# A change to a kernel

A Trainium2 kernel in raw Bass. Each change is traced through the code before it is run; then its result is given, and at the end why.

## The reference

~~~python
import numpy as np
import jax
import jax.numpy as jnp
def _softmax(x, axis=-1):
    return jax.nn.softmax(x, axis=axis)
def _gelu(x):
    return jax.nn.gelu(x, approximate=True)
def _silu(x):
    return jax.nn.silu(x)
def _sigmoid(x):
    return jax.nn.sigmoid(x)
def _layernorm(x, axis=-1, eps=1e-05):
    m = jnp.mean(x, axis=axis, keepdims=True)
    v = jnp.var(x, axis=axis, keepdims=True)
    return (x - m) / jnp.sqrt(v + eps)
def _scatter_add(tgt, idx, src, axis=0):
    return tgt.at[idx].add(src)
def _segment_sum(src, seg, n):
    return jax.ops.segment_sum(src, seg, n)
kernel_name = 'mk_cond_resid_d1_seqx_r2_4806c4'
def setup_inputs(seed: int=0):
    np.random.seed(seed)
    _w = jnp.asarray
    def _rec_inputs():
        import jax
        import jax.numpy as jnp
        _rk = jax.random.key(seed)
        x = 0.000341 + 1 * jax.random.normal(jax.random.fold_in(_rk, 1), (4, 1024, 512), jnp.float32)
        _lenS = 1024 - jax.random.randint(jax.random.fold_in(_rk, 7), (4,), 0, max(1, 1024 // 4) + 1, jnp.int32)
        _lenS2 = 1024 - jax.random.randint(jax.random.fold_in(_rk, 8), (4,), 0, max(1, 1024 // 4) + 1, jnp.int32)
        cond_512 = -0.003599 + 1.01223 * jax.random.normal(jax.random.fold_in(_rk, 11), (4, 256), jnp.float32)
        return (x, cond_512)
    x, cond_512 = _rec_inputs()
    def _L0_cond_setup():
        import jax, jax.numpy as jnp
        import numpy as np
        B, L, D = (8, 1024, 512)
        key = jax.random.key(seed)
        k0, k1, k2, k3 = jax.random.split(key, 4)
        hidden0 = jax.random.normal(k0, (B, D // 2), dtype=jnp.float32)
        hidden1 = jax.random.normal(k1, (B, D // 2), dtype=jnp.float32)
        x = jax.random.normal(k2, (B, L, D), dtype=jnp.float32)
        W = jax.random.normal(k3, (3 * D, D), dtype=jnp.float32) * (1.0 / np.sqrt(3 * D))
        b = jnp.zeros((D,), dtype=jnp.float32)
        return {'hidden0': hidden0, 'hidden1': hidden1, 'x': x, 'W': W, 'b': b}
    _L0_cond_all = _L0_cond_setup()
    _L0_cond_in = {k: v for k, v in _L0_cond_all.items() if k in ('W', 'b')}
    del _L0_cond_all
    return {'x': x, 'cond_512': cond_512, 'L0_cond_W': _L0_cond_in['W'], 'L0_cond_b': _L0_cond_in['b']}
def reference(x, cond_512, L0_cond_W, L0_cond_b):
    import jax
    import jax.numpy as jnp
    def _L0_cond_ref(hidden0, hidden1, x, W, b):
        import jax, jax.numpy as jnp
        import numpy as np
        B, L, D = (8, 1024, 512)
        hidden = jnp.concatenate([hidden0, hidden1], axis=-1)
        x_mean = jnp.mean(x, axis=1, keepdims=True)
        ones_L = jnp.ones((1, L, 1), dtype=x.dtype)
        fused = jnp.concatenate([x, x_mean * ones_L, hidden[:, None, :] * ones_L], axis=-1)
        relation = jax.nn.relu(jnp.einsum('bld,do->blo', fused, W) + b)
        return relation
    x = x + _L0_cond_ref(cond_512, cond_512, x, L0_cond_W, L0_cond_b)
    return x
_drawn_inputs = setup_inputs
def setup_inputs(seed=0):
    import zlib
    import numpy as np
    out = dict(_drawn_inputs(seed))
    spreads = {'L0_cond_b': (0.0, 0.1)}
    factors = {}
    for name, (base, spread) in spreads.items():
        noise = np.random.default_rng([zlib.crc32(name.encode()), seed]).standard_normal(out[name].shape)
        drawn = base * np.exp(spread * noise) if base else spread * noise
        out[name] = jnp.asarray(drawn.astype(out[name].dtype))
    for name, factor in factors.items():
        out[name] = (out[name] * factor).astype(out[name].dtype)
    return out
~~~

## The kernel

This version passes the check below. Lines that stand in the diff are not repeated here, as marked.

~~~python
from contextlib import ExitStack
import concourse.bass as bass
from concourse import mybir
F32 = mybir.dt.float32
F32R = mybir.dt.float32r
BF16 = mybir.dt.bfloat16
ALU = mybir.AluOpType
ACT = mybir.ActivationFunctionType
P = 128
Q = 32
NQ = P // Q
ORDER = (0, 2, 1, 3)
LOW, HIGH = (0, 1), (2, 3)
NL = 512
HL = NL // 2
LB = NL // Q
XT_BANKS = 2
Y_BANKS = 4
# ... lines 19 to 25 stand in the diff
    NK = D // P
    H = L // NL
    G = B * H
    CK = C // P
# ... lines 30 to 44 stand in the diff
    x_rows = x.rearrange("b (h r p) o -> (b h) p r o", h=H, p=P)
    out_rows = out.rearrange("b (h r p) o -> (b h) p r o", h=H, p=P)
# ... lines 47 to 52 stand in the diff
    def as_tiles(rows):
        return rows.rearrange("p t (j m) -> p t j m", j=NQ)
    with ExitStack() as ctx:
        def sb(name, shape, dt=F32):
            return ctx.enter_context(nc.sbuf_tensor(name, shape, dt))
        def psum(name, shape):
# ... lines 59 to 65 stand in the diff
        w2x = sb("w2x", [P, D])
        ones = sb("ones", [P, Q])
        w1h = sb("w1h", [P, NK, NK, P], F32R)
        w1l = sb("w1l", [P, NK, NK, P], F32R)
        xh = sb("xh", [P, SLOTS, NK, NL], F32R)
        xl = sb("xl", [P, SLOTS, NK, NL], F32R)
        relu_t = sb("relu_t", [P, RELU_RING, NL])
        back = sb("back", [P, BACK_RING, LB, Q])
# ... lines 74 to 87 stand in the diff
        ps_xt = psum("ps_xt", [P, XT_BANKS, NL])
# ... lines 89 to 102 stand in the diff
        mean_done, bias_summed, bias_ready = sem("mean_done"), sem("bias_summed"), sem("bias_ready")
        xt_ready, xh_ready, xl_ready = sem("xt_ready"), sem("xh_ready"), sem("xl_ready")
        y_ready, y_saved, relu_done = sem("y_ready"), sem("y_saved"), sem("relu_done")
        turned_back, added, late_added = sem("turned_back"), sem("added"), sem("late_added")
        last_x_landed = sem("last_x_landed")
        bias_stored, last_bias_landed = sem("bias_stored"), sem("last_bias_landed")
# ... lines 109 to 122 stand in the diff
        def load_w2(eng, quadrants):
# ... lines 124 to 140 stand in the diff
            load_x(sp, 1, ORDER)
            load_x(sp, 2, ORDER)
            load_w2(sp, ORDER)
# ... lines 144 to 149 stand in the diff
                load_x(sp, g, ORDER)
# ... lines 151 to 258 stand in the diff
            nc.scalar.activation(two_rows_r[:], two_rows[:], ACT.Copy).then_inc(rows_ready, 1)
            act.wait_ge(last_bias_landed, 16)
            nc.scalar.activation(last_hl[:], last_bias[:, D // 2:D], ACT.Copy).then_inc(last_hi_ready, 1)
# ... lines 262 to 283 stand in the diff
                    dve.wait_ge(added, n + 1 - BACK_RING)
                nc.vector.transpose(back[:, n % BACK_RING], relu_t[:, n % RELU_RING].rearrange("p (lb om) -> p lb om", om=Q)
# ... lines 286 to 292 stand in the diff
                    dve.wait_ge(mean_done, b)
                    dve.wait_ge(w2x_step, NK * b)
                nc.vector.tensor_tensor(bsum[:], xsum[:, H * b + 1], xsum[:, H * b + 2], ALU.add).then_inc(bsum_ready, 1)
                dve.wait_ge(bsum_ready, b + 1)
                nc.vector.tensor_scalar(w2x[:], w2[:, 0], bsum[:, 0:1], None, ALU.mult).then_inc(w2x_step, 1)
                for k in range(1, NK):
                    dve.wait_ge(w2x_step, NK * b + k)
                    nc.vector.scalar_tensor_tensor(out=w2x[:], in0=w2[:, k], scalar=bsum[:, k:k + 1], in1=w2x[:],
                                                   op0=ALU.mult, op1=ALU.add).then_inc(w2x_step, 1)
            def last_rows(step, r, y, cols):
                biased = relu_t[:, NK + r, cols]
                dve.wait_ge(y_ready, NK * LAST + step)
                nc.vector.tensor_tensor(biased, y, last_bias[:, cols], ALU.add).then_inc(last_biased, 1)
                dve.wait_ge(last_biased, step)
                nc.vector.scalar_tensor_tensor(out=last_x[:, r, cols], in0=biased, scalar=0.0, in1=last_x[:, r, cols],
# ... lines 308 to 320 stand in the diff
                    if n + 1 < end and not early:
                        turn_x(n + 1)
            nc.vector.memset(warm[:], 0.0).then_inc(warm_zeroed, 1)
            nc.vector.memset(ones[:], 1.0).then_inc(ones_set, 1)
            nc.vector.memset(two_rows[:], 0.0).then_inc(rows_zeroed, 1)
# ... lines 326 to 333 stand in the diff
            turn_and_split(pieces_to(1), pieces_to(H))
            turn_x(pieces_to(H))
            turn_and_split(pieces_to(H), pieces_to(H + 1))
            mean_terms(0)
            n_x = pieces_to(H + 1)
            turn_x(n_x)
            turn_and_split(n_x, n_x + NK)
            dve.wait_ge(const_summed, 1)
            dve.wait_ge(b_landed, 16 * NQ)
            nc.vector.tensor_tensor(const_row[:], ps_const[:, 0:P], b_row[:], ALU.add).then_inc(const_ready, 1)
            dve.wait_ge(const_ready, 1)
# ... lines 345 to 372 stand in the diff
                if r == NR - 2:
                    low = slice(P // 2, P)
                    dve.wait_ge(last_hi_ready, 1)
                    nc.vector.tensor_tensor(last_hl[low], last_bias[low, D // 2:D], last_hl[low], ALU.subtract).then_inc(last_hl_ready, 1)
                last_rows(r + 1, r, ps_y[:, r].rearrange("p (t j m) -> p j t m", t=NK, j=NQ), slice(0, D))
            last_rows(NR, NR - 1, ps_y[:, NR - 1, 0:D // 2], slice(0, D // 2))
            dve.wait_ge(y_ready, NK * LAST + NR + 1)
            rest = last_x[:, NR - 1, D // 2:D]
            nc.vector.scalar_tensor_tensor(out=rest, in0=ps_y[:, 0, 0:D // 2], scalar=0.0, in1=rest,
                                           op0=ALU.max, op1=ALU.add).then_inc(last_added, 1)
        @block.tensor
        def _(pe):
# ... lines 385 to 396 stand in the diff
                        pe.wait_ge(xl_ready, pieces_to(g) + k + 1)
                    last = product(slot, k, t)
                last.then_inc(y_ready, 1)
            def mean_bias(b):
                pe.wait_ge(w2x_step, NK * b + NK)
# ... lines 402 to 437 stand in the diff
            def const_product():
                pe.wait_ge(cond_spread, 1)
                pe.wait_ge(w3_landed, 16 * 2)
                for r in range(2):
                    for k in range(CK):
                        for j in range(NQ):
                            last = nc.tensor.matmul(ps_const[Q * j:Q * j + Q, 0:P], cond_t[:, k], w3[:, r, k, P * j:P * j + P],
# ... lines 445 to 451 stand in the diff
                    elif t == 1 and k == NK // 2:
                        const_product()
                        mean_bias(0)
                    last = product(H % SLOTS, k, t)
                last.then_inc(y_ready, 1)
# ... lines 457 to 472 stand in the diff
                nc.tensor.matmul(y, xh[:, slot, k, rows], cols_h, start=start, stop=False, skip_group_check=True)
# ... lines 474 to 480 stand in the diff
                    last = last_product(ps_y[:, r], k, r, w1h[:, k], w1l[:, k], k == 0, k == NK - 1)
# ... lines 482 to 488 stand in the diff
                if half == 1:
                    pe.wait_ge(rows_ready, 1)
                    pe.wait_ge(last_hl_ready, 1)
                    nc.tensor.matmul(y, two_rows_r[:], last_hl[:], start=True, stop=False, skip_group_check=True)
                for k in range(NK):
                    js = slice(half * NQ // 2, (half + 1) * NQ // 2)
                    cols_h = w1h[:, k].rearrange("p t (j m) -> p j t m", j=NQ)[:, js]
                    cols_l = w1l[:, k].rearrange("p t (j m) -> p j t m", j=NQ)[:, js]
                    last = last_product(y, k, NR - 1, cols_h, cols_l, k == 0 and half == 0, k == NK - 1)
                last.then_inc(y_ready, 1)
_INS = ['x', 'cond_512', 'L0_cond_W', 'L0_cond_b']
_OUTS = [((4, 1024, 512), 'float32')]
def kernel(**inputs):
    import numpy as _np
    import concourse.bacc as _bacc
    from concourse import mybir as _mybir
    from concourse.bass_utils import run_bass_kernel_spmd as _run
    nc = _bacc.Bacc("TRN2", target_bir_lowering=False, num_devices=1)
    arrays, args = {}, []
    for name in _INS:
        a = _np.ascontiguousarray(inputs[name])
        arrays[f"in_{name}_dram"] = a
        args.append(nc.dram_tensor(f"in_{name}_dram", a.shape, _mybir.dt.from_np(a.dtype), kind="ExternalInput").ap())
    for i, (shape, dtype) in enumerate(_OUTS):
        dt = _mybir.dt.from_np(_np.dtype(dtype))
        args.append(nc.dram_tensor(f"out_{i}_dram", shape, dt, kind="ExternalOutput").ap())
    build(nc, *args)
    r = _run(nc, [arrays], core_ids=[0])
    return r.results[0]["out_0_dram"]
~~~

## The check

Each version is built for the chip and then run in the instruction-level simulator with its race detector on. The run must end, and the outputs must be finite and agree with the reference within bounds. A version can fail by a data race, a semaphore race, a deadlock, NaN or inf, wrong values, a read of memory that it has not written, or a refusal by the build. The simulator fills memory that was never written with NaN and refuses most reads of bytes that still belong to an earlier tile.

## Change 1, to the kernel above

~~~diff
--- before.py
+++ after.py
@@ -19,7 +19,8 @@
 SLOTS = 4
 RELU_RING = 8
 BACK_RING = 4
-WARM = 14
+WARM = 5
+WARM_2 = 3
 def build(nc, x, cond, w, bvec, out):
     B, L, D = x.shape
     C = cond.shape[1]
@@ -30,15 +31,15 @@
     LAST = G - 1
     assert D == NK * P and D == NQ * NK * Q and H == 2 and w.shape == (3 * D, D) and 2 * C == D
     assert B == 4 and NK % XT_BANKS == 0 and NK == Y_BANKS == BACK_RING and RELU_RING == H * NK
-    pieces = [(0, l, HL, k) for l in (0, HL) for k in range(NK)]
-    pieces += [(g, 0, NL, k) for g in range(1, G) for k in range(NK)]
+    pieces = [(g, k) for g in range(1, G) for k in range(NK)]
     def pieces_to(g):
-        return NK * g + NK * (g > 0 if isinstance(g, int) else 1)
-    tiles = [(g, t) for g in range(LAST) for t in range(NK)]
+        return NK * (g - 1)
+    tiles = [(g, t) for g in range(1, LAST) for t in range(NK)]
     DVE_ADDS = 2
-    SAVED = H * NK
-    def steps_of_x(n, ahead):
-        return 1 if SLOTS <= n // NK + ahead < G else 0
+    SAVED = NK
+    def steps_of_x(g, ahead):
+        return 1 if SLOTS <= g + ahead < G else 0
+    DVE_T = NK // 2
     xv = x.rearrange("b (h lb lm) (j e) -> (b h) j lm lb e", h=H, lm=Q, j=NQ)
     ov = out.rearrange("b (h lb lm) (j e) -> (b h) j lm lb e", h=H, lm=Q, j=NQ)
     NR = NL // P
@@ -47,6 +48,7 @@
     wv = w[0:2 * D, :].rearrange("(s j k m) o -> s j m k o", s=2, j=NQ, m=Q)
     w3v = w[2 * D:3 * D, :].rearrange("(r p k) o -> r p k o", r=2, k=CK)
     cv = cond.rearrange("b (j e) -> j b e", j=NQ)
+    first_line = nc.dram_tensor("first_line", [D], F32).ap()
     bias_line = nc.dram_tensor("bias_line", [D], F32).ap()
     def by_tile(rows):
         return rows.rearrange("p (j t m) -> p t j m", j=NQ, t=NK)
@@ -59,7 +61,9 @@
             return ctx.enter_context(nc.psum_tensor(name, shape, F32))
         def sem(name):
             return ctx.enter_context(nc.semaphore(name))
-        xa = sb("xa", [P, G, LB, P])
+        xa = sb("xa", [P, G - 1, LB, P])
+        x0 = sb("x0", [P, NR, D])
+        unit = sb("unit", [P, P])
         w1 = sb("w1", [P, NK, D])
         w2 = sb("w2", [P, NK, D])
         w3 = sb("w3", [P, 2, CK, D])
@@ -74,14 +78,16 @@
         cond_c = sb("cond_c", [P, Q, CK])
         cond_t = sb("cond_t", [P, CK, Q])
         b_row = sb("b_row", [P, P])
+        x0sum = sb("x0sum", [P, NR, NK])
         xsum = sb("xsum", [P, G + 1, NK])
         bsum = sb("bsum", [P, NK])
+        first_bias = sb("first_bias", [P, D])
         last_bias = sb("last_bias", [P, D])
         two_rows = sb("two_rows", [P, P])
         two_rows_r = sb("two_rows_r", [P, P], F32R)
         last_hl = sb("last_hl", [P, D // 2], F32R)
         const_row = sb("const_row", [P, P])
-        bias_row = sb("bias_row", [P, P])
+        bias_row = sb("bias_row", [P, B, P])
         bias = sb("bias", [P, B, NK, Q])
         warm = sb("warm", [P, NL], BF16)
         act_warm = sb("act_warm", [P, 1])
@@ -89,14 +95,19 @@
         ps_y = psum("ps_y", [P, Y_BANKS, NL])
         ps_const = psum("ps_const", [P, NL])
         ps_mean = psum("ps_mean", [P, NL])
-        x0_landed = [sem(f"x0_landed{h}") for h in range(2)]
+        x0_landed = [sem(f"x0_landed{r}") for r in range(NR)]
         x_landed = [sem(f"x_landed{g}") for g in range(G)]
         w1_landed = [sem(f"w1_landed{k}") for k in range(NK - 1)]
         w2_landed, w3_landed = sem("w2_landed"), sem("w3_landed")
         cond_landed, b_landed = sem("cond_landed"), sem("b_landed")
         stored = sem("stored")
         warm_zeroed, cond_zeroed, ones_set = sem("warm_zeroed"), sem("cond_zeroed"), sem("ones_set")
-        w1h_ready, w1l_ready = sem("w1h_ready"), sem("w1l_ready")
+        w1h_ready, w1h_rest_ready, w1l_ready = sem("w1h_ready"), sem("w1h_rest_ready"), sem("w1l_ready")
+        unit_filled, unit_ready = sem("unit_filled"), sem("unit_ready")
+        x0_ordered = sem("x0_ordered")
+        x0t_ready, x0h_ready, x0l_ready, x0_summed = sem("x0t_ready"), sem("x0h_ready"), sem("x0l_ready"), sem("x0_summed")
+        first_stored, first_bias_landed = sem("first_stored"), sem("first_bias_landed")
+        first_biased, first_added = sem("first_biased"), sem("first_added")
         cond_spread, const_summed, const_ready = sem("cond_spread"), sem("const_summed"), sem("const_ready")
         halves_summed, bsum_ready = sem("halves_summed"), sem("bsum_ready")
         w2x_step = sem("w2x_step")
@@ -109,14 +120,12 @@
         last_biased, last_added = sem("last_biased"), sem("last_added")
         rows_zeroed, rows_set, rows_ready = sem("rows_zeroed"), sem("rows_set"), sem("rows_ready")
         last_hi_ready, last_hl_ready = sem("last_hi_ready"), sem("last_hl_ready")
-        def load_x0(eng, half, quadrants):
-            lbs = slice(half * LB // 2, (half + 1) * LB // 2)
-            for j in quadrants:
-                eng.dma_start(xa[Q * j:Q * j + Q, 0, lbs], xv[0, j, :, lbs]).then_inc(x0_landed[half], 16)
+        def load_x0(eng, r, first=0, end=P):
+            eng.dma_start(x0[first:end, r], x_rows[0, first:end, r]).then_inc(x0_landed[r], 16)
         def load_x(eng, g, quadrants):
             for l in range(0, LB, LB // H):
                 for j in quadrants:
-                    eng.dma_start(xa[Q * j:Q * j + Q, g, l:l + LB // H], xv[g, j, :, l:l + LB // H]).then_inc(x_landed[g], 16)
+                    eng.dma_start(xa[Q * j:Q * j + Q, g - 1, l:l + LB // H], xv[g, j, :, l:l + LB // H]).then_inc(x_landed[g], 16)
         def load_w1(eng, first, end, quadrants):
             for j in quadrants:
                 eng.dma_start(w1[Q * j:Q * j + Q, first:end], wv[0, j, :, first:end]).then_inc(w1_landed[first], 16)
@@ -124,17 +133,28 @@
             for j in quadrants:
                 eng.dma_start(w2[Q * j:Q * j + Q], wv[1, j]).then_inc(w2_landed, 16)
         last_x = w3[:].rearrange("p r k o -> p (r k) o")
+        y0 = w1
+        def x0_part(r, all_k=False):
+            return 1 if r == 0 and not all_k else r + 2
+        def turned_x0(r, ks=slice(0, NK)):
+            bank = ps_const[:] if r == 0 and ks.stop == 1 else ps_xt[:, r % XT_BANKS]
+            return bank.rearrange("p (k l) -> p k l", k=NK)[:, ks]
+        x0_blocks = w3[:].rearrange("p r k o -> p (r k) o")
+        def by_block(rows):
+            return rows.rearrange("p (j k m) -> p k j m", j=NQ, k=NK)
         def store_last(eng, r, cols, added_steps):
             eng.wait_ge(last_added, added_steps)
             eng.dma_start(out_rows[LAST, :, r, cols], last_x[:, r, cols]).then_inc(stored, 16)
         block = ctx.enter_context(nc.Block())
         @block.sync
         def _(sp):
-            load_x0(sp, 0, LOW)
+            load_x0(sp, 0, 0, P // 2)
             load_w1(sp, 0, 1, LOW)
+            load_x0(sp, 1, 0, P // 2)
             load_w1(sp, 1, 2, LOW)
-            load_w1(sp, 2, NK, LOW)
-            load_x0(sp, 1, LOW)
+            load_x0(sp, 2)
+            load_w1(sp, 2, NK, ORDER)
+            load_x0(sp, 3)
             sp.wait_ge(cond_zeroed, 1)
             for j in range(NQ):
                 sp.dma_start(cond_c[Q * j:Q * j + B], cv[j].rearrange("b (m k) -> b m k", k=CK)).then_inc(cond_landed, 16)
@@ -144,6 +164,7 @@
             for j in range(NQ):
                 sp.dma_start(b_row[Q * j:Q * j + Q], bvec[P * j:P * j + P].partition_broadcast(Q)).then_inc(b_landed, 16)
             load_x(sp, 3, ORDER)
+            sp.wait_ge(x0t_ready, NR + 1)
             for r in range(2):
                 sp.dma_start(w3[:, r], w3v[r]).then_inc(w3_landed, 16)
             for g in range(SLOTS, G):
@@ -151,108 +172,139 @@
             sp.wait_ge(const_summed, 1)
             for r in range(NR):
                 sp.dma_start(last_x[:, r], x_rows[LAST, :, r]).then_inc(last_x_landed, 16)
-            for g in range(LAST):
+            for g in range(1, LAST):
                 if g == LAST - 2:
                     sp.wait_ge(bias_summed, B)
                     for j in range(NQ):
-                        sp.dma_start(bias_line[P * j:P * j + P], bias_row[Q * j + B - 1]).then_inc(bias_stored, 16)
+                        sp.dma_start(bias_line[P * j:P * j + P], bias_row[Q * j + B - 1, B - 1]).then_inc(bias_stored, 16)
                     sp.wait_ge(bias_stored, 16 * NQ)
                     sp.dma_start(last_bias[:], bias_line.partition_broadcast(P)).then_inc(last_bias_landed, 16)
                 if g < LAST - 1:
-                    sp.wait_ge(added, NK * (g + 1))
+                    sp.wait_ge(added, NK * g)
                 else:
-                    sp.wait_ge(added, NK * LAST - DVE_ADDS)
+                    sp.wait_ge(added, NK * (LAST - 1) - DVE_ADDS)
                     sp.wait_ge(late_added, DVE_ADDS)
                 for j in ORDER:
-                    sp.dma_start(ov[g, j], xa[Q * j:Q * j + Q, g]).then_inc(stored, 16)
+                    sp.dma_start(ov[g, j], xa[Q * j:Q * j + Q, g - 1]).then_inc(stored, 16)
+                if g == SLOTS:
+                    for r in range(NR):
+                        sp.wait_ge(first_added, r + 1)
+                        sp.dma_start(out_rows[0, :, r], x0[:, r]).then_inc(stored, 16)
             for r in range(NR - 1):
                 store_last(sp, r, slice(0, D), r + 1)
             store_last(sp, NR - 1, slice(D // 2, D), NR + 1)
-            sp.wait_ge(stored, 16 * (NQ * LAST + NR + 1))
+            sp.wait_ge(stored, 16 * (NQ * (LAST - 1) + NR + NR + 1))
         @block.gpsimd
         def _(pool):
+            nc.gpsimd.memset(unit[:], 1.0).then_inc(unit_filled, 1)
+            pool.wait_ge(unit_filled, 1)
+            nc.gpsimd.affine_select(out=unit[:], in_=unit[:], pattern=[[-1, P]], compare_op=ALU.is_equal, fill=0.0,
+                                    base=0, channel_multiplier=1).then_inc(unit_ready, 1)
             nc.gpsimd.memset(cond_c[:], 0.0).then_inc(cond_zeroed, 1)
             for k in range(NK):
                 pool.wait_ge(w1_landed[min(k, NK - 2)], 16 * NQ)
                 pool.wait_ge(w1h_ready, k + 1)
+                if k == 0:
+                    pool.wait_ge(w1h_rest_ready, 1)
                 nc.gpsimd.tensor_tensor(as_tiles(w1l[:, k]), by_tile(w1[:, k]), as_tiles(w1h[:, k]),
                                         ALU.subtract).then_inc(w1l_ready, 1)
             def residual(g, t, n):
                 pool.wait_ge(turned_back, n)
                 rows = xa[:, g, :, Q * t:Q * t + Q]
                 nc.gpsimd.tensor_tensor(rows, rows, back[:, t], ALU.add).then_inc(added, 1)
-            with pool.Fori(0, LAST - 1) as g:
+            for t in range(NK):
+                residual(0, t, t + 1)
+            pool.wait_ge(first_bias_landed, 16)
+            for r in range(NR):
+                pool.wait_ge(y_saved, r + 1)
+                nc.gpsimd.tensor_tensor(y0[:, r], y0[:, r], first_bias[:], ALU.add).then_inc(first_biased, 1)
+            with pool.Fori(1, LAST - 2) as g:
                 for t in range(NK):
                     residual(g, t, NK * g + t + 1)
             for t in range(NK - DVE_ADDS):
-                residual(LAST - 1, t, NK * (LAST - 1) + t + 1)
+                residual(LAST - 2, t, NK * (LAST - 2) + t + 1)
         @block.scalar
         def _(act):
-            load_x0(act, 0, HIGH)
+            load_x0(act, 0, P // 2, P)
             act.wait_ge(ones_set, 1)
             nc.scalar.activation(act_warm[:], ones[:, 0:1], ACT.Relu)
             load_w1(act, 0, 1, HIGH)
+            load_x0(act, 1, P // 2, P)
             load_w1(act, 1, 2, HIGH)
-            load_w1(act, 2, NK, HIGH)
-            load_x0(act, 1, HIGH)
             def w1_high(k):
                 act.wait_ge(w1_landed[min(k, NK - 2)], 16 * NQ)
-                nc.scalar.activation(as_tiles(w1h[:, k]), by_tile(w1[:, k]), ACT.Copy).then_inc(w1h_ready, 1)
+                ts = slice(0, NK if k else DVE_T)
+                nc.scalar.activation(as_tiles(w1h[:, k])[:, ts], by_tile(w1[:, k])[:, ts], ACT.Copy).then_inc(w1h_ready, 1)
+            def x0_high(r, ks=slice(0, NK)):
+                act.wait_ge(x0t_ready, x0_part(r, ks.stop == NK))
+                nc.scalar.activation(xh[:, 0, ks, P * r:P * r + P], turned_x0(r, ks), ACT.Copy).then_inc(x0h_ready, 1)
             def x_high(n):
-                g, l, nl, k = pieces[n]
-                part = g + 1 if g else l // HL
+                g, k = pieces[n]
                 act.wait_ge(xt_ready, n + 1)
-                nc.scalar.activation(xh[:, g % SLOTS, k, l:l + nl], ps_xt[:, n % XT_BANKS, 0:nl], ACT.Copy,
-                                     accum_out=xsum[:, part, k:k + 1]).then_inc(xh_ready, 1)
+                nc.scalar.activation(xh[:, g % SLOTS, k], ps_xt[:, n % XT_BANKS], ACT.Copy,
+                                     accum_out=xsum[:, g + 1, k:k + 1]).then_inc(xh_ready, 1)
+            def save_rows(r):
+                act.wait_ge(y_ready, r + 1)
+                act.wait_ge(w1l_ready, NK)
+                nc.scalar.activation(by_tile(y0[:, r]), ps_y[:, r].rearrange("p (t j m) -> p t j m", t=NK, j=NQ), ACT.Copy).then_inc(y_saved, 1)
             def save(n):
-                act.wait_ge(y_ready, n + 1)
-                nc.scalar.activation(relu_t[:, n % RELU_RING], ps_y[:, n % Y_BANKS], ACT.Copy).then_inc(y_saved, 1)
+                act.wait_ge(y_ready, NR + n + 1)
+                nc.scalar.activation(relu_t[:, n], ps_y[:, n], ACT.Copy).then_inc(y_saved, 1)
             def relu(n):
                 g, t = tiles[n]
                 products, slot = ps_y[:, t], n % RELU_RING
                 if n < SAVED:
-                    act.wait_ge(y_saved, n + 1)
+                    act.wait_ge(y_saved, NR + n + 1)
                     products = relu_t[:, slot]
                 else:
-                    act.wait_ge(y_ready, n + 1)
-                    act.wait_ge(turned_back, n + 1 - RELU_RING)
-                if n % (H * NK) == 0:
+                    act.wait_ge(y_ready, NR + n + 1)
+                    if n >= RELU_RING:
+                        act.wait_ge(turned_back, n + 1 - RELU_RING)
+                if t == 0 and (g == 1 or g % H == 0):
                     act.wait_ge(bias_ready, g // H + 1)
                 nc.scalar.activation(relu_t[:, slot], products, ACT.Relu,
                                      bias=bias[:, g // H, t, g // H:g // H + 1]).then_inc(relu_done, 1)
-            x_high(0)
-            x_high(1)
+            x0_high(0, slice(0, 1))
             w1_high(0)
+            x0_high(0, slice(1, NK))
+            x0_high(1)
             w1_high(1)
-            for k in range(2, NK):
-                x_high(k)
-                w1_high(k)
-            for n in range(NK, pieces_to(H) - 2):
-                x_high(n)
-            save(0)
-            x_high(pieces_to(H) - 2)
-            x_high(pieces_to(H) - 1)
-            for n in range(1, NK):
-                save(n)
+            x0_high(2)
+            w1_high(2)
+            w1_high(3)
+            x0_high(3)
+            n_x = pieces_to(1)
+            x_high(n_x)
+            x_high(n_x + 1)
+            save_rows(0)
+            x_high(n_x + 2)
+            save_rows(1)
+            x_high(n_x + 3)
+            save_rows(2)
+            save_rows(3)
             n_x = pieces_to(H)
             x_high(n_x)
             x_high(n_x + 1)
-            save(NK)
+            save(0)
             x_high(n_x + 2)
             x_high(n_x + 3)
-            save(NK + 1)
-            save(NK + 2)
+            save(1)
+            save(2)
             n_x += NK
             x_high(n_x)
             x_high(n_x + 1)
-            save(NK + 3)
+            save(3)
             x_high(n_x + 2)
             x_high(n_x + 3)
             n_x += NK
-            assert n_x == pieces_to(SLOTS) and SAVED == 2 * NK
+            act.wait_ge(bias_summed, 1)
+            act.dma_start(first_line.rearrange("(j e) -> j e", j=NQ), bias_row[0:P:Q, 0]).then_inc(first_stored, 16)
             for n in range(len(tiles)):
                 relu(n)
-                for _n in range(steps_of_x(n, 2)):
+                if n == SAVED - 1:
+                    act.wait_ge(first_stored, 16)
+                    act.dma_start(first_bias[:], first_line.partition_broadcast(P)).then_inc(first_bias_landed, 16)
+                for _n in range(steps_of_x(tiles[n][0], 2)):
                     x_high(n_x)
                     n_x += 1
             act.wait_ge(rows_set, 2)
@@ -262,22 +314,32 @@
             store_last(act, NR - 1, slice(0, D // 2), NR)
         @block.vector
         def _(dve):
+            def x0_low(r, ks=slice(0, NK)):
+                dve.wait_ge(x0h_ready, x0_part(r, ks.stop == NK))
+                nc.vector.tensor_tensor(xl[:, 0, ks, P * r:P * r + P], turned_x0(r, ks), xh[:, 0, ks, P * r:P * r + P],
+                                        ALU.subtract).then_inc(x0l_ready, 1)
+            def order_x0(r, ks=slice(0, NK)):
+                if ks.start == 0:
+                    dve.wait_ge(x0_landed[r], 16 * 2 if r < 2 else 16)
+                nc.vector.tensor_copy(x0_blocks[:, r].rearrange("p (k j m) -> p k j m", k=NK, j=NQ)[:, ks],
+                                      by_block(x0[:, r])[:, ks]).then_inc(x0_ordered, 1)
+            def x0_sum(r, ks=slice(0, NK)):
+                nc.vector.tensor_reduce(out=x0sum[:, r, ks], in_=turned_x0(r, ks), op=ALU.add, axis=mybir.AxisListType.X).then_inc(x0_summed, 1)
             def turn_x(n):
-                g, l, nl, k = pieces[n]
+                g, k = pieces[n]
                 if k == 0:
-                    if g == 0:
-                        dve.wait_ge(x0_landed[l // HL], 16 * NQ)
-                    else:
-                        dve.wait_ge(x_landed[g], 16 * NQ * H)
+                    dve.wait_ge(x_landed[g], 16 * NQ * H)
                 if n >= XT_BANKS:
                     dve.wait_ge(xl_ready, n + 1 - XT_BANKS)
-                nc.vector.transpose(ps_xt[:, n % XT_BANKS, 0:nl],
-                                    xa[:, g, l // Q:(l + nl) // Q, Q * k:Q * k + Q]).then_inc(xt_ready, 1)
+                else:
+                    dve.wait_ge(x0l_ready, x0_part(NR - XT_BANKS + n))
+                    dve.wait_ge(x0_summed, x0_part(NR - XT_BANKS + n))
+                nc.vector.transpose(ps_xt[:, n % XT_BANKS], xa[:, g - 1, :, Q * k:Q * k + Q]).then_inc(xt_ready, 1)
             def x_low(n):
-                g, l, nl, k = pieces[n]
+                g, k = pieces[n]
                 dve.wait_ge(xh_ready, n + 1)
-                nc.vector.tensor_tensor(xl[:, g % SLOTS, k, l:l + nl], ps_xt[:, n % XT_BANKS, 0:nl],
-                                        xh[:, g % SLOTS, k, l:l + nl], ALU.subtract).then_inc(xl_ready, 1)
+                nc.vector.tensor_tensor(xl[:, g % SLOTS, k], ps_xt[:, n % XT_BANKS], xh[:, g % SLOTS, k],
+                                        ALU.subtract).then_inc(xl_ready, 1)
             def turn_back(n):
                 dve.wait_ge(relu_done, n + 1)
                 if n >= BACK_RING:
@@ -286,7 +348,9 @@
                                     ).then_inc(turned_back, 1)
             def mean_terms(b):
                 if b == 0:
-                    nc.vector.tensor_tensor(xsum[:, 1], xsum[:, 0], xsum[:, 1], ALU.add).then_inc(halves_summed, 1)
+                    dve.wait_ge(x0_summed, NR + 1)
+                    nc.vector.tensor_reduce(out=xsum[:, 1], in_=x0sum[:].rearrange("p r k -> p k r"), op=ALU.add,
+                                            axis=mybir.AxisListType.X).then_inc(halves_summed, 1)
                     dve.wait_ge(w2_landed, 16 * NQ)
                     dve.wait_ge(halves_summed, 1)
                 else:
@@ -308,13 +372,13 @@
                                                op0=ALU.max, op1=ALU.add).then_inc(last_added, 1)
             def sum_bias(b):
                 dve.wait_ge(mean_done, b + 1)
-                nc.vector.scalar_tensor_tensor(out=bias_row[:], in0=ps_mean[:, 0:P], scalar=1.0 / L, in1=const_row[:],
+                nc.vector.scalar_tensor_tensor(out=bias_row[:, b], in0=ps_mean[:, 0:P], scalar=1.0 / L, in1=const_row[:],
                                                op0=ALU.mult, op1=ALU.add).then_inc(bias_summed, 1)
                 dve.wait_ge(bias_summed, b + 1)
-                nc.vector.transpose(bias[:, b], bias_row[:].rearrange("p (t b) -> p t b", b=Q)).then_inc(bias_ready, 1)
+                nc.vector.transpose(bias[:, b], bias_row[:, b].rearrange("p (t b) -> p t b", b=Q)).then_inc(bias_ready, 1)
             def turn_and_split(first, end):
                 for n in range(first, end):
-                    early = n + 1 < end and pieces[n + 1][3] > 0
+                    early = n + 1 < end and pieces[n + 1][1] > 0
                     if early:
                         turn_x(n + 1)
                     x_low(n)
@@ -326,8 +390,23 @@
             dve.wait_ge(rows_zeroed, 1)
             for p in (0, P // 2):
                 nc.vector.memset(two_rows[p:p + 1], 1.0).then_inc(rows_set, 1)
-            turn_x(0)
-            turn_and_split(0, pieces_to(1))
+            order_x0(0, slice(0, 1))
+            order_x0(0, slice(1, NK))
+            x0_low(0, slice(0, 1))
+            dve.wait_ge(w1_landed[0], 16 * NQ)
+            nc.vector.tensor_copy(as_tiles(w1h[:, 0])[:, DVE_T:NK], by_tile(w1[:, 0])[:, DVE_T:NK]).then_inc(w1h_rest_ready, 1)
+            order_x0(1)
+            x0_low(0, slice(1, NK))
+            x0_low(1)
+            x0_sum(0, slice(0, 1))
+            x0_sum(0, slice(1, NK))
+            order_x0(2)
+            x0_sum(1)
+            x0_low(2)
+            order_x0(3)
+            x0_sum(2)
+            x0_low(3)
+            x0_sum(3)
             dve.wait_ge(cond_landed, 16 * NQ)
             nc.vector.transpose(cond_t[:], cond_c[:].rearrange("p m k -> p k m")).then_inc(cond_spread, 1)
             turn_x(pieces_to(1))
@@ -345,28 +424,37 @@
             sum_bias(0)
             mean_terms(1)
             n_x = pieces_to(SLOTS)
+            def add_first(r):
+                dve.wait_ge(first_biased, r + 1)
+                nc.vector.scalar_tensor_tensor(out=x0[:, r], in0=y0[:, r], scalar=0.0, in1=x0[:, r],
+                                               op0=ALU.max, op1=ALU.add).then_inc(first_added, 1)
             for n in range(len(tiles)):
-                if n == 2:
-                    sum_bias(1)
-                elif n == NK * (H + 1):
+                g, t = tiles[n]
+                if t == 0 and g == H + 1:
+                    add_first(0)
+                    add_first(1)
                     sum_bias(2)
-                elif n == NK * H * (B - 1):
+                elif t == 0 and g == H + 3:
+                    add_first(2)
+                    add_first(3)
+                elif t == 0 and g == LAST - 1:
                     sum_bias(B - 1)
                 turn_back(n)
+                if n == 0:
+                    sum_bias(1)
                 if n >= len(tiles) - DVE_ADDS:
-                    g, t = tiles[n]
-                    rows = xa[:, g, :, Q * t:Q * t + Q]
+                    rows = xa[:, g - 1, :, Q * t:Q * t + Q]
                     dve.wait_ge(turned_back, n + 1)
                     nc.vector.tensor_tensor(rows, rows, back[:, t], ALU.add).then_inc(late_added, 1)
-                for _n in range(steps_of_x(n, 3)):
-                    if n % NK == 0:
+                for _n in range(steps_of_x(g, 3)):
+                    if t == 0:
                         turn_x(n_x)
-                    if n % NK < NK - 1:
+                    if t < NK - 1:
                         turn_x(n_x + 1)
                     x_low(n_x)
                     n_x += 1
-                if n // NK + SLOTS - 1 < G and n // NK > 0 and n // NK % H == 0 and n % NK == NK - 1:
-                    mean_terms(n // NK // H + 1)
+                if g in (H, 2 * H) and t == NK - 1:
+                    mean_terms(g // H + 1)
             dve.wait_ge(last_bias_landed, 16)
             dve.wait_ge(last_x_landed, 16 * NR)
             for r in range(NR - 1):
@@ -385,12 +473,10 @@
             pe.wait_ge(warm_zeroed, 1)
             for _n in range(WARM):
                 nc.tensor.matmul(ps_mean[:], warm[:, 0:P], warm[:], start=True, stop=True)
-            def mm(t, ls, lhs, rhs, start=False, stop=False):
-                return nc.tensor.matmul(ps_y[:, t, ls], lhs, rhs, start=start, stop=stop, skip_group_check=True)
-            def product(slot, k, t, ls=slice(0, NL)):
-                mm(t, ls, w1h[:, k, t], xh[:, slot, k, ls], start=(k == 0))
-                mm(t, ls, w1h[:, k, t], xl[:, slot, k, ls])
-                return mm(t, ls, w1l[:, k, t], xh[:, slot, k, ls], stop=(k == NK - 1))
+            def product(slot, k, t):
+                nc.tensor.matmul(ps_y[:, t], w1h[:, k, t], xh[:, slot, k], start=(k == 0), stop=False, skip_group_check=True)
+                nc.tensor.matmul(ps_y[:, t], w1h[:, k, t], xl[:, slot, k], start=False, stop=False, skip_group_check=True)
+                return nc.tensor.matmul(ps_y[:, t], w1l[:, k, t], xh[:, slot, k], start=False, stop=(k == NK - 1), skip_group_check=True)
             def tile(g, slot, t):
                 for k in range(NK):
                     if t == 0:
@@ -402,36 +488,70 @@
                 for j in range(NQ):
                     last = nc.tensor.matmul(ps_mean[Q * j:Q * j + Q, 0:P], ones[:, 0:Q], w2x[:, P * j:P * j + P], start=True, stop=True)
                 last.then_inc(mean_done, 1)
-            def group0_low(half, k):
-                ls = slice(half * HL, (half + 1) * HL)
-                if half == 0:
+            def turn_x0(r):
+                if r == 0:
+                    pe.wait_ge(unit_ready, 1)
+                if r >= XT_BANKS:
+                    pe.wait_ge(x0l_ready, x0_part(r - XT_BANKS, True))
+                    pe.wait_ge(x0_summed, x0_part(r - XT_BANKS, True))
+                for k in range(NK):
+                    if k < 2:
+                        pe.wait_ge(x0_ordered, x0_part(r, k > 0))
+                    last = nc.tensor.transpose(turned_x0(r, slice(k, k + 1))[:, 0], x0_blocks[:, r, P * k:P * k + P], unit[:])
+                    if k == NK - 1 or r + k == 0:
+                        last.then_inc(x0t_ready, 1)
+            def rows_high(r, k):
+                pe.wait_ge(x0h_ready, x0_part(r, k > 0))
+                if r == 0:
+                    pe.wait_ge(w1h_ready, k + 1)
+                    if k == 0:
+                        pe.wait_ge(w1h_rest_ready, 1)
+                rows = slice(P * r, P * r + P)
+                nc.tensor.matmul(ps_y[:, r], xh[:, 0, k, rows], w1h[:, k], start=(k == 0), stop=False, skip_group_check=True)
+            def rows_low_x(r, k):
+                pe.wait_ge(x0l_ready, x0_part(r, k > 0))
+                rows = slice(P * r, P * r + P)
+                nc.tensor.matmul(ps_y[:, r], xl[:, 0, k, rows], w1h[:, k], start=False, stop=False, skip_group_check=True)
+            def rows_low_w(r, k):
+                if r == 0:
                     pe.wait_ge(w1l_ready, k + 1)
-                for t in range(NK):
-                    mm(t, ls, w1l[:, k, t], xh[:, 0, k, ls])
-            for half in range(2):
-                ls = slice(half * HL, (half + 1) * HL)
-                for k in range(NK):
-                    pe.wait_ge(xh_ready, NK * half + k + 1)
-                    if half == 0:
-                        pe.wait_ge(w1h_ready, k + 1)
-                    if half == 1 and k == NK - 1:
-                        pe.wait_ge(xl_ready, NK * H)
-                        for t in range(NK):
-                            mm(t, ls, w1h[:, k, t], xh[:, 0, k, ls])
-                            mm(t, ls, w1h[:, k, t], xl[:, 0, k, ls])
-                            mm(t, ls, w1l[:, k, t], xh[:, 0, k, ls], stop=True).then_inc(y_ready, 1)
-                        break
-                    for t in range(NK):
-                        mm(t, ls, w1h[:, k, t], xh[:, 0, k, ls], start=(half == 0 and k == 0))
-                    pe.wait_ge(xl_ready, NK * half + k + 1)
-                    for t in range(NK):
-                        mm(t, ls, w1h[:, k, t], xl[:, 0, k, ls])
-                    if half == 0 and k > 0:
-                        group0_low(half, k - 1)
-                    elif half == 1:
-                        group0_low(half, k)
-                if half == 0:
-                    group0_low(half, NK - 1)
+                rows = slice(P * r, P * r + P)
+                last = nc.tensor.matmul(ps_y[:, r], xh[:, 0, k, rows], w1l[:, k], start=False, stop=(k == NK - 1), skip_group_check=True)
+                if k == NK - 1:
+                    last.then_inc(y_ready, 1)
+            turn_x0(0)
+            for _n in range(WARM_2):
+                nc.tensor.matmul(ps_mean[:, 0:HL], warm[:, 0:P], warm[:, 0:HL], start=True, stop=True)
+            rows_high(0, 0)
+            rows_low_x(0, 0)
+            turn_x0(1)
+            rows_low_w(0, 0)
+            rows_high(1, 0)
+            rows_low_w(1, 0)
+            rows_low_x(1, 0)
+            rows_high(0, 1)
+            rows_low_x(0, 1)
+            rows_high(1, 1)
+            rows_low_x(1, 1)
+            turn_x0(2)
+            rows_low_w(0, 1)
+            rows_low_w(1, 1)
+            for k in (0, 1):
+                rows_high(2, k)
+                rows_low_x(2, k)
+                rows_low_w(2, k)
+            for k in (2, 3):
+                for r in range(3):
+                    rows_high(r, k)
+                    rows_low_x(r, k)
+                if k == 2:
+                    turn_x0(3)
+                for r in range(3):
+                    rows_low_w(r, k)
+            for k in range(NK):
+                rows_high(3, k)
+                rows_low_x(3, k)
+                rows_low_w(3, k)
             for t in range(NK):
                 pe.wait_ge(y_saved, t + 1)
                 tile(1, 1, t)
@@ -445,7 +565,7 @@
                                                     start=(r == 0 and k == 0), stop=(r == 1 and k == CK - 1))
                 last.then_inc(const_summed, 1)
             for t in range(NK):
-                pe.wait_ge(y_saved, NK + t + 1)
+                pe.wait_ge(y_saved, NR + t + 1)
                 for k in range(NK):
                     if t == 0:
                         pe.wait_ge(xl_ready, pieces_to(H) + k + 1)
@@ -457,16 +577,13 @@
                 if t == 2:
                     pe.wait_ge(bias_ready, 1)
                     mean_bias(1)
-            with pe.Fori(1, B - 1) as b:
+            for g in range(H + 1, LAST):
                 for t in range(NK):
-                    pe.wait_ge(relu_done, NK * H * b + t + 1)
-                    tile(H * b + 1, (H * b + 1) % SLOTS, t)
-                for t in range(NK):
-                    pe.wait_ge(relu_done, NK * (H * b + 1) + t + 1)
-                    tile(H * b + H, (H * b + H) % SLOTS, t)
-                    if t == 2:
-                        pe.wait_ge(bias_ready, b + 1)
-                        mean_bias(b + 1)
+                    pe.wait_ge(relu_done, NK * (g - 2) + t + 1)
+                    tile(g, g % SLOTS, t)
+                    if g % H == 0 and t == 2:
+                        pe.wait_ge(bias_ready, g // H)
+                        mean_bias(g // H)
             def last_product(y, k, r, cols_h, cols_l, start, stop):
                 rows = slice(P * r, P * r + P)
                 slot = LAST % SLOTS
@@ -474,7 +591,7 @@
                 nc.tensor.matmul(y, xh[:, slot, k, rows], cols_l, start=False, stop=False, skip_group_check=True)
                 return nc.tensor.matmul(y, xl[:, slot, k, rows], cols_h, start=False, stop=stop, skip_group_check=True)
             for r in range(NR - 1):
-                pe.wait_ge(relu_done, NK * (LAST - 1) + r + 1)
+                pe.wait_ge(relu_done, NK * (LAST - 2) + r + 1)
                 for k in range(NK):
                     if r == 0:
                         pe.wait_ge(xl_ready, pieces_to(LAST) + k + 1)
@@ -482,7 +599,7 @@
                 last.then_inc(y_ready, 1)
             for half in range(2):
                 if half == 0:
-                    pe.wait_ge(relu_done, NK * LAST)
+                    pe.wait_ge(relu_done, NK * (LAST - 1))
                 else:
                     pe.wait_ge(last_biased, 1)
                 y = ps_y[:, (NR - 1) * (1 - half), 0:D // 2]
~~~

### Trace

1. Hunks in order.
 - Constants: `WARM` 5, `WARM_2` 3. `pieces` and `tiles` start at group 1, `pieces_to(g)` is 4(g-1), `SAVED` is 4.
 - DRAM `first_line`. `xa` drops a group; new `x0`, `unit`, `x0sum`, `first_bias`; `bias_row` is [P, B, P].
 - New semaphores `x0_*`, `x0t/x0h/x0l_ready`, `unit_*`, `w1h_rest_ready`, `first_*`.
 - `y0` aliases `w1`; `x0_blocks` aliases `w3`.
 - SP: new load order, `w3` loads behind `x0t_ready` 5, group 0 stores, new `stored` total.
 - Pool: identity, bias add on `y0`, residual renumbered.
 - ACT: `x0_high`, `save_rows`, `first_line` DMAs.
 - DVE: `order_x0`, `x0_low`, `x0_sum`, `add_first`.
 - PE: group 0 by rows, Fori replaced by a Python loop, new counts.

2. Space, in bytes per partition. `xa` 57344, `x0` 8192, `unit` 512, `w1`/`w2`/`w3` 24576, `w2x` 2048, `ones` 128, `w1h`/`w1l` 16384, `xh`/`xl` 65536, `relu_t` 16384, `back` 8192: 199296. `cond_c`/`cond_t` 512, `b_row` 512, `x0sum` 64, `xsum` 144, `bsum` 16, two bias tensors 4096, two-row tensors 1024, `last_hl` 1024, `const_row` 512, `bias_row` 2048, `bias` 2048, `warm` 1024, `act_warm` 4: 212324. The Trainium skill's SBUF page gives 224 less 16 KiB, about 208 KiB. It fits by about 500 bytes; padding the small tensors to 32 bytes adds 60. PSUM stays at 2+4+1+1 = 8 banks.

3. Is the group 0 layout right? `by_block` sends column 128j+32k+m to block k, position 32j+m. After the transpose that is partition 32j+m, the row order of `wv`. `xh[:, 0, k, P*r:P*r+P]` holds rows 128r+p, as in `x_rows`. The product has columns (t j m), and `save_rows` writes them through `by_tile` back to natural order. The layouts agree.

4. Count of parts. `x0_part` gives 1 for the first block of r=0, then 2, 3, 4, 5. PE increments `x0t_ready` at r=0,k=0 and at k=3 of every r: 5. ACT's `x0_high` order is (0,first), (0,rest), 1, 2, 3, and DVE's ordering, low and sum sequences are the same. `order_x0` waits 32 for r<2 (two half loads) and 16 otherwise. `w1_landed[0]`, `[1]`, `[2]` each receive four DMAs, 64.

5. Bank conflicts? r=0,k=0 goes to `ps_const`, so ACT and DVE read it while PE writes blocks 1 to 3 to `ps_xt` bank 0. ACT reads bank 0 only at `x0t_ready` 2. `turn_x0(2)` waits `x0l_ready` 2 and `x0_summed` 2; `turn_x0(3)` waits 3 and 3. DVE's `turn_x(0)` and `(1)` wait for 4 and 5. DVE's reads of a turned block follow ACT's through `x0h_ready`. `const_product` reuses `ps_const` after PE observed `x0_summed` 2. Every handover of a bank is covered.

6. Does the start cycle? PE transposes r0, then needs `w1h_ready` 1, `w1h_rest_ready`, `x0l_ready` 1; DVE gives the latter two before `order_x0(1)`. `turn_x0(1)` needs ordered 3, available. `rows_high(1,0)` needs `x0h_ready` 3, from `x0_high(1)`, before `w1_high(1)`. `turn_x0(2)` needs ordered 4, which DVE reaches after sums of r0, needing nothing later. `turn_x0(3)` needs ordered 5, after `x0_low(2)`, from `x0_high(2)`, from `turn_x0(2)`. `w1_high(2)` and `(3)` precede `x0_high(3)`. No cycle.

7. Accumulation in `ps_y[:, r]`: `start` is only on `rows_high(r, 0)`, first in each bank; `stop` is on `rows_low_w(r, 3)`, last. The r=0 waits on weights come before every other row at each k. `y_ready` reaches 4.

8. Aliases. Is `w1` still read when `save_rows` writes it? `act.wait_ge(w1l_ready, NK)` covers Pool; Pool waited `w1h_rest_ready`, covering DVE's copy; ACT's own reads precede and PE's products depended on them. Is `w3` loaded over `x0_blocks`? `sp.wait_ge(x0t_ready, NR + 1)` means all transposes are complete, and matmuls complete in order.

9. `unit`: memset to 1, a wait on `unit_filled`, then `affine_select` keeps p-i==0 and fills 0. This is a 128×128 identity, and PE waits `unit_ready`.

10. Mean: `x0sum` is written five times, `x0_summed` 5 is waited, the reduce writes `xsum[:, 1]`, and `halves_summed` is waited before use. Group 1 writes `xsum[:, 2]`. `mean_terms(2)` after g=2 needs groups 4 and 5: DVE handles group g+3, so 5 is done. `mean_terms(3)` after g=4 needs group 7: done.

11. First bias: `bias_row[0:P:Q, 0]` takes partitions 0, 32, 64, 96, which hold batch 0, each with 128 columns; `first_line` is then in natural order. Only dim 0 steps partitions, which the skill's DMA page leaves as the partition dim. ACT waits `bias_summed` 1, and 16 on `first_stored` before the broadcast. Later `sum_bias` calls write other slots.

12. Pool can block on `first_bias_landed`; does DVE starve? ACT issues the DMA after relu(3), needing only bias 0. `turn_back(4..7)` wait for `added` 1..4, given before that block. `turn_back(8)` needs 5, from the Fori after the four bias adds; `add_first` waits only on those adds.

13. Steady state, g=1: `x_low(12)` needs `xh_ready` 13, after relu(4), which needs `bias_ready` 2. Could DVE be stuck before `sum_bias(1)`? It stands at n==0 after `turn_back(0)`, before `x_low(12)`. At g=3, `sum_bias(2)` needs PE at group 4, t=2: `relu_done` 11, `w2x_step` 12, `bias_ready` 2. `x_low(19)` already forced relu(11), and `mean_terms(2)` came before. At g=6, `mean_done` 4 needs `relu_done` 19 and `w2x_step` 16, both reached.

14. Slots: ACT writes group 4 to slot 0 during g=2, after `y_ready` 4; group 7 to slot 3 after group 5's relu, with group 3 finished. PE group g waits `relu_done` 4(g-2)+t+1, the relu of group g-1, tile t.

15. The tail: tiles 20 to 23 now use `relu_t` slots 4 to 7, which `last_rows` overwrites. DVE itself read them, and the wait `turned_back` 24 precedes. `y_ready` before the last group is 4+24 = 28 = NK*LAST. `added` is 22 = 24-2. Stores: 24+4+5 = 33 = 4*6+4+4+1.

16. Forecast. No fault was found on the printed lines. The riskiest new access is PE's reuse of `ps_xt` by `turn_x0(r)`, closed by its waits on `x0l_ready` and `x0_summed`. The remaining doubt is the margin of about 500 bytes and builder acceptance of `affine_select` and the partition-stepped DMA. The version is expected to pass.

Verdict before the run: it passes the check (chance of passing: 82 in 100).

### Result

The version passed the check.

## Why change 1 passed

A near version failed with a data race:

~~~text
PsumBankConflict: PSUM bank conflict (core 0): Activation READ(ps_xt) and the earlier PE WRITE(ps_xt) both use PSUM bank 0, partitions 0-31, and nothing orders them: the earlier instruction is PE instruction #9 and engine Activation is only synchronized with PE instructions through #6.
Prior Instruction I-805 :  PE Matmult out=[dt.float32@ps_xt_set+384:[[1024, 128], [1, 128]]] in=[dt.float32@unit_set:[[128, 128], [1, 128]], dt.float32@w3_set+384:[[2048, 128], [1, 128]]] start_tensor_calc=True stop_tensor_calc=True is_transpose=True tile_size=(128, 128) tile_position=(0, 0)  update:S[x0t_ready]++1
[cut]
~~~

From that version to this one (the hunks that bear on the fault; 4 others are left out):

~~~diff
--- before.py
+++ after.py
@@ -137,6 +137,7 @@
         def x0_part(r, all_k=False):
             return 1 if r == 0 and not all_k else r + 2
-        def turned_x0(r):
-            return ps_xt[:, r % XT_BANKS].rearrange("p (k l) -> p k l", k=NK)
+        def turned_x0(r, ks=slice(0, NK)):
+            bank = ps_const[:] if r == 0 and ks.stop == 1 else ps_xt[:, r % XT_BANKS]
+            return bank.rearrange("p (k l) -> p k l", k=NK)[:, ks]
         x0_blocks = w3[:].rearrange("p r k o -> p (r k) o")
         def by_block(rows):
@@ -237,5 +238,5 @@
             def x0_high(r, ks=slice(0, NK)):
                 act.wait_ge(x0t_ready, x0_part(r, ks.stop == NK))
-                nc.scalar.activation(xh[:, 0, ks, P * r:P * r + P], turned_x0(r)[:, ks], ACT.Copy).then_inc(x0h_ready, 1)
+                nc.scalar.activation(xh[:, 0, ks, P * r:P * r + P], turned_x0(r, ks), ACT.Copy).then_inc(x0h_ready, 1)
             def x_high(n):
                 g, k = pieces[n]
@@ -316,5 +317,5 @@
             def x0_low(r, ks=slice(0, NK)):
                 dve.wait_ge(x0h_ready, x0_part(r, ks.stop == NK))
-                nc.vector.tensor_tensor(xl[:, 0, ks, P * r:P * r + P], turned_x0(r)[:, ks], xh[:, 0, ks, P * r:P * r + P],
+                nc.vector.tensor_tensor(xl[:, 0, ks, P * r:P * r + P], turned_x0(r, ks), xh[:, 0, ks, P * r:P * r + P],
                                         ALU.subtract).then_inc(x0l_ready, 1)
             def order_x0(r, ks=slice(0, NK)):
@@ -492,9 +494,9 @@
                 if r >= XT_BANKS:
                     pe.wait_ge(x0l_ready, x0_part(r - XT_BANKS, True))
-                    pe.wait_ge(x0_summed, r - XT_BANKS + 1)
+                    pe.wait_ge(x0_summed, x0_part(r - XT_BANKS, True))
                 for k in range(NK):
                     if k < 2:
                         pe.wait_ge(x0_ordered, x0_part(r, k > 0))
-                    last = nc.tensor.transpose(turned_x0(r)[:, k], x0_blocks[:, r, P * k:P * k + P], unit[:])
+                    last = nc.tensor.transpose(turned_x0(r, slice(k, k + 1))[:, 0], x0_blocks[:, r, P * k:P * k + P], unit[:])
                     if k == NK - 1 or r + k == 0:
                         last.then_inc(x0t_ready, 1)
~~~

The fragile place is the early handover of group 0's first turned block. PE raises `x0t_ready` at `r + k == 0` and goes on to blocks 1 to 3 after a wait on `x0_ordered` only, with no wait for the readers of block 0. At count 1, ACT runs `x0_high(0, slice(0, 1))`, followed by DVE's `x0_low`.

In the near version all four blocks lay in `ps_xt` bank 0. Its message names PE instruction #9, a transpose writing `ps_xt` at +384, which is block 3. ACT was synchronized only through #6. With `WARM = 5`, #1 to #5 are the warm matmuls and #6 is block 0's transpose. The ACT instruction is not printed; it is likely `x0_high(0, slice(0, 1))`. It read block 0, at other columns than #9 wrote, so the conflict is over the bank.

The line that prevents it is `bank = ps_const[:] if r == 0 and ks.stop == 1 else ps_xt[:, r % XT_BANKS]`. Writer and readers all call `turned_x0` with the slice, so PE, ACT and DVE agree on the place. The other three blocks are read only after `x0t_ready` 2, raised by block 3.

The message gives the rule: two engines on one bank and the same partitions need an order. The Trainium skill's PSUM page says the same by bank and 32-partition quadrant, disjoint columns included, and says the chip raises `PSUM_COLLISION`. No chip run of either version is shown.

The trace in hindsight. The forecast was right. Step 5 decided it: it put block 0 in `ps_const`, ACT's bank 0 read at `x0t_ready` 2, and the later reuse behind 2 and 3. Recounted: 212324 bytes against about 212,800 leaves about 500; `turned_back` reaches 24, `added` 22, and the stores total 33. Step 16 ranked the reuse by `turn_x0(r)` as riskiest, while the near run broke at the first handover, which step 5 had already closed. The pass settles for the build and simulator the doubts over space, `affine_select` and the partition-stepped `bias_row[0:P:Q, 0]` DMA; the chip is not run.

To carry over. When a change signals part of a PSUM bank ready early, check whether the producer still writes other columns of that bank after the signal. If it does, give the early part its own bank, or have the producer wait for the early part's readers before those writes; with its own bank, the writer and every reader must pick that bank by the same condition.
